# Hand-over from attention to the first gate/up pass, and the start of each following unit's input quantisation

A Trainium2 kernel in raw Bass, reviewed for correctness before it was run.

## The reference

~~~python
import numpy as np
import jax
import jax.numpy as jnp
def _softmax(x, axis=-1):
    return jax.nn.softmax(x, axis=axis)
def _gelu(x):
    return jax.nn.gelu(x, approximate=True)
def _silu(x):
    return jax.nn.silu(x)
def _sigmoid(x):
    return jax.nn.sigmoid(x)
def _layernorm(x, axis=-1, eps=1e-05):
    m = jnp.mean(x, axis=axis, keepdims=True)
    v = jnp.var(x, axis=axis, keepdims=True)
    return (x - m) / jnp.sqrt(v + eps)
def _scatter_add(tgt, idx, src, axis=0):
    return tgt.at[idx].add(src)
def _segment_sum(src, seg, n):
    return jax.ops.segment_sum(src, seg, n)
kernel_name = 'mk_flamingo_gated_d1_seqx_r4_b1c8b3'
def setup_inputs(seed: int=0):
    np.random.seed(seed)
    _w = jnp.asarray
    def _rec_inputs():
        import jax
        import jax.numpy as jnp
        _rk = jax.random.key(seed)
        x = 7.22e-05 + 1 * jax.random.normal(jax.random.fold_in(_rk, 1), (16, 128, 512), jnp.float32)
        _lenS = 128 - jax.random.randint(jax.random.fold_in(_rk, 7), (16,), 0, max(1, 128 // 4) + 1, jnp.int32)
        _lenS2 = 128 - jax.random.randint(jax.random.fold_in(_rk, 8), (16,), 0, max(1, 128 // 4) + 1, jnp.int32)
        _ctx_512P = jax.random.normal(jax.random.fold_in(_rk, 11), (16, 16, 128), jnp.float32)
        _ctx_512c = jax.random.dirichlet(jax.random.fold_in(_rk, 511), 0.3 * jnp.ones((16,), jnp.float32), (16, 128))
        _ctx_512t = jnp.einsum('bsk,bkd->bsd', _ctx_512c, _ctx_512P)
        _ctx_512t = _ctx_512t * jax.lax.rsqrt(jnp.mean(jnp.square(_ctx_512t)) + 1e-12) * 0.953939
        ctx_512 = -0.000514642 + 1.00011 * (_ctx_512t + 0.3 * jax.random.normal(jax.random.fold_in(_rk, 611), (16, 128, 128), jnp.float32))
        _g = jax.random.normal(jax.random.fold_in(_rk, 9001), (2, 1), jnp.float32)
        _g = jnp.sign(_g) * jnp.maximum(jnp.abs(_g), 1.0) + (_g == 0) * 1.0
        g_xattn = _g[0]
        g_ffn = _g[1]
        return (x, ctx_512, g_xattn, g_ffn)
    x, ctx_512, g_xattn, g_ffn = _rec_inputs()
    def _L0_xattn_setup():
        import jax, jax.numpy as jnp
        import numpy as np
        import math
        NUM_Q_HEADS = 32
        NUM_KV_HEADS = 8
        key = jax.random.key(seed)
        k1, k2, k3 = jax.random.split(key, 3)
        B, S, E = (2, 512, 512)
        kv_E = NUM_KV_HEADS * (E // NUM_Q_HEADS)
        q = jax.random.normal(k1, (B, S, E), dtype=jnp.float32)
        k = jax.random.normal(k2, (B, S, kv_E), dtype=jnp.float32)
        v = jax.random.normal(k3, (B, S, kv_E), dtype=jnp.float32)
        return {'q': q, 'k': k, 'v': v}
    _L0_xattn_all = _L0_xattn_setup()
    _L0_xattn_in = {k: v for k, v in _L0_xattn_all.items() if k in ()}
    del _L0_xattn_all
    def _L0_ffn_setup():
        import jax, jax.numpy as jnp
        import numpy as np
        EPS = 1e-05
        def fwht(x):
            orig_shape = x.shape
            n = orig_shape[-1]
            x = x.reshape(-1, n)
            h = 1
            while h < n:
                x = x.reshape(-1, n // (2 * h), 2, h)
                a, b = (x[:, :, 0, :], x[:, :, 1, :])
                x = jnp.stack([a + b, a - b], axis=2).reshape(-1, n)
                h *= 2
            return (x * (1.0 / np.sqrt(n))).reshape(orig_shape)
        def act_quant(x):
            scale = 127.0 / jnp.clip(jnp.max(jnp.abs(x), axis=-1, keepdims=True), EPS)
            q = jnp.clip(jnp.round(x * scale), -128.0, 127.0) / scale
            return x + jax.lax.stop_gradient(q - x)
        def weight_quant(w):
            scale = jnp.clip(jnp.mean(jnp.abs(w)), EPS)
            q = jnp.clip(jnp.round(w / scale), -1.0, 1.0) * scale
            return w + jax.lax.stop_gradient(q - w)
        def h_bitlinear(x, w):
            xq = act_quant(fwht(x))
            wq = weight_quant(w)
            return jnp.einsum('bsh,oh->bso', xq, wq)
        key = jax.random.key(seed)
        k1, k2, k3, k4 = jax.random.split(key, 4)
        H, I = (512, 2048)
        B, S = (2, 512)
        hidden_states = jax.random.normal(k1, (B, S, H), dtype=jnp.float32)
        w_gate = jax.random.normal(k2, (I, H), dtype=jnp.float32) * 0.02
        w_up = jax.random.normal(k3, (I, H), dtype=jnp.float32) * 0.02
        w_down = jax.random.normal(k4, (H, I), dtype=jnp.float32) * 0.02
        return {'hidden_states': hidden_states, 'w_gate': w_gate, 'w_up': w_up, 'w_down': w_down}
    _L0_ffn_all = _L0_ffn_setup()
    _L0_ffn_in = {k: v for k, v in _L0_ffn_all.items() if k in ('w_gate', 'w_up', 'w_down')}
    del _L0_ffn_all
    return {'x': x, 'ctx_512': ctx_512, 'g_xattn': g_xattn, 'g_ffn': g_ffn, 'L0_ffn_w_gate': _L0_ffn_in['w_gate'], 'L0_ffn_w_up': _L0_ffn_in['w_up'], 'L0_ffn_w_down': _L0_ffn_in['w_down']}
def reference(x, ctx_512, g_xattn, g_ffn, L0_ffn_w_gate, L0_ffn_w_up, L0_ffn_w_down):
    import jax
    import jax.numpy as jnp
    def _L0_xattn_ref(q, k, v):
        import jax, jax.numpy as jnp
        import numpy as np
        import math
        NUM_Q_HEADS = 32
        NUM_KV_HEADS = 8
        B, S, E = q.shape
        H, KV = (NUM_Q_HEADS, NUM_KV_HEADS)
        D = E // H
        G = H // KV
        scale = math.sqrt(D)
        qh = q.reshape(B, S, KV, G, D).transpose(0, 2, 3, 1, 4)
        kh = k.reshape(B, S, KV, D).transpose(0, 2, 1, 3)
        vh = v.reshape(B, S, KV, D).transpose(0, 2, 1, 3)
        scores = jnp.einsum('bkgsd,bktd->bkgst', qh, kh) / scale
        weights = jax.nn.softmax(scores, axis=-1)
        out = jnp.einsum('bkgst,bktd->bkgsd', weights, vh)
        return out.transpose(0, 3, 1, 2, 4).reshape(B, S, E)
    def _L0_ffn_ref(hidden_states, w_gate, w_up, w_down):
        import jax, jax.numpy as jnp
        import numpy as np
        EPS = 1e-05
        def fwht(x):
            orig_shape = x.shape
            n = orig_shape[-1]
            x = x.reshape(-1, n)
            h = 1
            while h < n:
                x = x.reshape(-1, n // (2 * h), 2, h)
                a, b = (x[:, :, 0, :], x[:, :, 1, :])
                x = jnp.stack([a + b, a - b], axis=2).reshape(-1, n)
                h *= 2
            return (x * (1.0 / np.sqrt(n))).reshape(orig_shape)
        def act_quant(x):
            scale = 127.0 / jnp.clip(jnp.max(jnp.abs(x), axis=-1, keepdims=True), EPS)
            q = jnp.clip(jnp.round(x * scale), -128.0, 127.0) / scale
            return x + jax.lax.stop_gradient(q - x)
        def weight_quant(w):
            scale = jnp.clip(jnp.mean(jnp.abs(w)), EPS)
            q = jnp.clip(jnp.round(w / scale), -1.0, 1.0) * scale
            return w + jax.lax.stop_gradient(q - w)
        def h_bitlinear(x, w):
            xq = act_quant(fwht(x))
            wq = weight_quant(w)
            return jnp.einsum('bsh,oh->bso', xq, wq)
        gate = h_bitlinear(hidden_states, w_gate)
        up = h_bitlinear(hidden_states, w_up)
        return h_bitlinear(jax.nn.silu(gate) * up, w_down)
    x = x + jnp.tanh(g_xattn[0]) * _L0_xattn_ref(_layernorm(x, axis=-1), ctx_512, ctx_512)
    x = x + jnp.tanh(g_ffn[0]) * _L0_ffn_ref(_layernorm(x, axis=-1), L0_ffn_w_gate, L0_ffn_w_up, L0_ffn_w_down)
    return x
_drawn_inputs = setup_inputs
def setup_inputs(seed=0):
    import zlib
    import numpy as np
    out = dict(_drawn_inputs(seed))
    spreads = {}
    factors = {}
    for name, (base, spread) in spreads.items():
        noise = np.random.default_rng([zlib.crc32(name.encode()), seed]).standard_normal(out[name].shape)
        drawn = base * np.exp(spread * noise) if base else spread * noise
        out[name] = jnp.asarray(drawn.astype(out[name].dtype))
    for name, factor in factors.items():
        out[name] = (out[name] * factor).astype(out[name].dtype)
    return out
~~~

## The kernel before

This version passed the check below.

Parts that the change does not touch are left out, as marked.

~~~python
from contextlib import ExitStack
import concourse.bass as bass
from concourse import mybir
F32 = mybir.dt.float32
F32R = mybir.dt.float32r
BF16 = mybir.dt.bfloat16
ALU = mybir.AluOpType
ACT = mybir.ActivationFunctionType
AX_X = mybir.AxisListType.X
P = 128
NB = 16
E = 512
NKV, G, D = 8, 4, 16
NH = NKV * G
HALF = NH // 2
ROWS = 2 * D
SLOT = 32
QUARTERS = 4
LEAD = 7
CHUNK = 4
I = 2048
NC = I // P
NJ = E // P
UB = 4
NU = NB // UB
UT = UB * P
T8 = P // NC
NG = UT // T8
NCH = 12
NGU = 8
GS = 3
CH = 2048
EPS = 1e-5
MAGIC = 12582912.0
C_E = float(E) ** -0.5
C_I = float(I) ** -0.5
QMAX = 127.0
# ... lines 38 to 54 left out
def flamingo_block(nc, x, k_t, v, w, gates, ident, had, had16, g_mask, g_mask_t, t_mask, out):
    with ExitStack() as ctx:
        def sb(name, shape, dt):
            return ctx.enter_context(nc.sbuf_tensor(name, shape, dt))
        sems = {}
        def sem(name):
            if name not in sems:
                sems[name] = ctx.enter_context(nc.semaphore(name))
            return sems[name]
        ps = ctx.enter_context(nc.psum_tensor("ps", [P, 8, 512], F32))
        x_all = sb("x_all", [P, NB, E], F32)
        wst = sb("wst", [P, 25600], F32)
        with nc.sbuf_tensor("reg", [P, 16384], F32) as reg:
            pass
        y_split = nc.sbuf_tensor("y_split", [P, 8, 512], F32R)
# ... lines 70 to 75 left out
        DOWN_AT = (14336, 15360, 0, 2048, 1024, 4096, 5120, 6144)
        RAW_AT = (0, 1, 2, 3, 4, 5, 6, 11, 12, 13, 14, 15, 7, 8, 9, 10)
# ... lines 78 to 110 left out
        X = wst[:, 12288:20480].rearrange("p (g c t) -> p g c t", g=NG, c=NC)
# ... lines 112 to 116 left out
        RING = 4
# ... lines 118 to 120 left out
        Z = reg_rest[:, 4096:12288].rearrange("p (g a) -> p g a", g=NG)
# ... lines 122 to 160 left out
        C_BANKS = 2
        M_BANK = ps[:, 6, 0:256].bitcast(BF16)
        LONE = QUARTERS * NB - 6
# ... lines 164 to 169 left out
        FIRST_TURN, FIRST_HAD, SECOND_TURN = (0, 3, 6, 9), (2, 5, 8, 11), (6, 9, 12, 15)
        INPUT_PEAK, INPUT_ROUND = {3: 0, 6: 1, 9: 2, 12: 3}, {4: 0, 7: 1, 10: 2, 13: 3}
        PEAKS = {5: 0, 8: 1, 11: 2}
        Y_BANKS, Z_BANKS = (4, 5, 3), (6, 7)
        LAST_DVE, LAST_ACT = (0, 2, 4, 6), (1, 3, 5, 7)
        AHEAD = 11
        KEPT_FILL = {14: (11, 16)}
        LAST_PEAKS = {5: 0, 7: 1, 9: 2, 11: 3, 13: 4, 14: 5}
        KEPT_OUT = {3: 1, 5: 2, 6: 3}
        DOWN_TO, KEPT_TO, LAST_TO = (7, 4, 5, 2), (0, 1, 2, 6), (7, 0, 1, 2)
        ABS_DVE = {b: (3 * b,) for b in range(5)}
        ABS_ACT = {**{b: (3 * b + 1, 3 * b + 2) for b in range(5)}, 5: (15,)}
        SHIFT = {7: (0, 1), 8: (2,), 9: (3, 4), 10: (5,), 11: (6, 7), 12: (8,), 13: (9, 10), 14: (11,), 15: (12, 13)}
        SIGN = {8: (0, 1), 9: (2,), 10: (3, 4), 11: (5,), 12: (6, 7), 13: (8,), 14: (9, 10), 15: (11,)}
        SIGN_LAST = {3: 21, 5: 22, 7: 23}
        SIGN_LATE = {2: 12, 3: 13, 5: 14, 6: 15}
        DOWN_ACT, DOWN_DVE = {0: 16, 1: 18, 4: 20, 5: 22}, {0: 17, 2: 19, 4: 21, 5: 23}
        EARLY_TURN = {7: 0, 9: 1, 11: 2, 13: 3}
        EARLY_HAD = {8: 0, 10: 1, 12: 2, 14: 3}
        EARLY_SECOND = {9: 0, 11: 1, 13: 2, 15: 3}
        MIDDLE = 6
        FIRST_DMA = 5
        SECOND_UNIT = {13: (0, 1), 15: (2, 3)}
        FRONTS = {5: 0, 7: 1, 9: 2, 11: 3}
        EARLY = range(7, 14)
        G_PLACE = 5
        ROUND_ACT = {9: 0, 11: 1}
        G_BANKS = (0, 2)
        U_BANKS = (1, 3, 6)
        T_BANK = ps[:, 7, :]
        O_BANK = ps[:, 6, :]
        def had_bank(b):
            return O_BANK if b in EARLY else T_BANK
        block = ctx.enter_context(nc.Block())
        def attention(step):
            for b in range(17):
                step(b)
        def exists(n):
            return 0 <= n < NB
        def m_count(n):
            return 16 * len(range(FIRST_DMA + (n - FIRST_DMA) % 2, n + 1, 2))
        def m_ready(eng, n):
            if n < FIRST_DMA:
                eng.wait_ge(sem("mt_done"), n + 1)
            else:
                eng.wait_ge(sem(f"m_in{n % 2}"), m_count(n))
        @block.sync
        def _(sp):
            def load_keys(c, heads=range(NKV)):
                for kv in heads:
                    i, a = kv % 4, kv // 4
                    sp.dma_start(kpad[c % 2][32 * i + D * a:32 * i + D * a + D, :, a, :],
                                 k_t.rearrange("(d k) (b t) -> k d b t", k=NKV, b=NB)[kv, :, CHUNK * c:CHUNK * c + CHUNK, :]
# ... lines 223 to 259 left out
            def turn_maxima(n):
                sp.wait_ge(sem("ms"), 5 * n + 5)
                sp.wait_ge(sem("cols_done"), QUARTERS * (n - 1))
                sp.dma_start_transpose(m_t[n % 2].rearrange("p (g q) -> p g q", g=G), m_parts).then_inc(sem(f"m_in{n % 2}"), 16)
            def more_keys(c):
                sp.wait_ge(sem("cols_done"), QUARTERS * CHUNK * (c - 1))
                load_keys(c)
                sp.wait_ge(sem("v_set"), c)
                load_values(c)
            more_keys(2)
            for b in range(FIRST_DMA - 1, NB):
                if b == 8:
                    more_keys(3)
                if b == 12:
                    sp.wait_ge(sem("cols_done"), 3 * CHUNK * QUARTERS)
                    sp.wait_ge(sem("pv_done"), 2 * 3 * CHUNK)
                    load_down(18)
# ... lines 277 to 279 left out
                if exists(b + 1):
                    turn_maxima(b + 1)
            sp.wait_ge(sem("cols_done"), NB * QUARTERS)
            sp.wait_ge(sem("v_set"), NB // CHUNK)
            sp.wait_ge(sem("tq_done"), NB)
# ... lines 285 to 315 left out
        def _(pool):
            pool.memset(ones_f[:, :], 1.0).then_inc(sem("ones_set"), 1)
            pool.memset(mhalf[:, :], -0.5).then_inc(sem("mhalf_set"), 1)
            pool.memset(m_magic[:, :], -MAGIC).then_inc(sem("mhalf_set"), 1)
# ... lines 320 to 362 left out
            def split_max(n):
                if not exists(n):
                    return
                pool.wait_ge(sem("max_done"), 2 * (QUARTERS * n + QUARTERS))
                if n > FIRST_DMA:
                    pool.wait_ge(sem(f"m_in{(n - 1) % 2}"), m_count(n - 1))
# ... lines 369 to 373 left out
                ones = ones_f[:, 0:NH].rearrange("p (g i a) -> p g i a", g=G, i=4)
                pool.tensor_tensor(part[0], nm, ones, ALU.mult).then_inc(step, 1)
                pool.wait_ge(step, base + 1)
                pool.tensor_tensor(m_rest, nm, part[0], ALU.subtract).then_inc(step, 1)
                pool.wait_ge(step, base + 2)
                pool.tensor_tensor(part[1], m_rest, ones, ALU.mult).then_inc(step, 1)
                pool.wait_ge(step, base + 3)
                pool.tensor_tensor(m_rest, m_rest, part[1], ALU.subtract).then_inc(step, 1)
                pool.wait_ge(step, base + 4)
                pool.tensor_tensor(part[2], m_rest, ones, ALU.mult).then_inc(step, 1)
            def add_attention(n, kvh):
                if not exists(n):
                    return
                pool.wait_ge(sem("fin_done"), 2 * n + kvh + 1)
                xv = x_all[:, n, :].rearrange("p (d h) -> p d h", d=D)[:, :, HALF * kvh:HALF * kvh + HALF]
                pool.tensor_tensor(xv, xv, att[kvh], ALU.add).then_inc(sem(f"x1_done{kvh}"), 1)
# ... lines 390 to 405 left out
            def early_scales(tb):
                pool.wait_ge(sem("f_c"), 4 * tb + 4)
                reach(pool, sem("f_t2"), tb)
                pool.tensor_scalar(diag[:, :], ident_f[:, :], f_max[:, 4:5], None, ALU.mult).then_inc(sem("f_dg"), 1)
                pool.tensor_scalar(m8_first[:, tb, :], t8m[:, :], f_max[:, 5:6], None, ALU.mult).then_inc(sem("f_dg"), 1)
            def butterflies(tb):
# ... lines 412 to 420 left out
                pool.tensor_tensor(x4[:, :, 1, :], b4[:, :, 0, :], b4[:, :, 1, :], ALU.subtract).then_inc(sem("f_b2"), 1)
            def step(b):
                split_max(b + 1)
                rsqrt_q(b + 4)
# ... lines 425 to 492 left out
        def _(pe):
# ... lines 494 to 539 left out
            def column_pair(b, j):
                c, a = QUARTERS * b + j, j // 2
                if c == LONE:
                    pe.wait_ge(sem("max_done"), 2 * QUARTERS * NB)
                for k in range(2):
                    pe.wait_ge(sem("exp_done"), c + k - (1 if c + k == LONE else 2))
                    for m, i in enumerate((2 * k, 2 * k + 1)):
                        pe.matmul(ps[:, column_bank(c + k) + m, :], kpad[b // CHUNK % 2][strip(i), b % CHUNK, a, :],
# ... lines 548 to 554 left out
            def weigh(n, kvh):
                if not exists(n):
                    return
                if kvh == 0 and n % CHUNK == 0:
                    pe.wait_ge(sem("v_set"), n // CHUNK + 1)
                pe.wait_ge(sem("exp_done"), QUARTERS * n + 2 * kvh + 2)
                reach(pe, sem("oev_done"), 2 * n + kvh)
                if kvh == 0 and n in EARLY_HAD and n in EARLY:
                    pe.wait_ge(sem("f_hc"), EARLY_HAD[n] + 1)
                if kvh == 0 and n in EARLY_TURN:
                    pe.wait_ge(sem("f_xt"), EARLY_TURN[n] + 1)
                if kvh == (1 if n in EARLY else 0) and exists(n + 3):
                    pe.wait_ge(sem("qt_done"), n + 4)
                if kvh == 1 and n + 1 < FIRST_DMA:
                    pe.wait_ge(sem("mt_done"), n + 2)
                if kvh == 1 and n == MIDDLE:
                    pe.wait_ge(sem("wsum_done"), 1)
                for l in range(4):
                    last = pe.matmul(O_BANK[SLOT * l:SLOT * l + SLOT, :], v_pad[n // CHUNK % 2][:, n % CHUNK, 4 * kvh + l, :],
                                     probs[:, 4 * kvh + l, :], start=True, stop=True, tile_position=(0, SLOT * l))
                last.then_inc(sem("pv_done"), 1)
            def turn_out(n, kvh):
                if not exists(n):
                    return
                pe.wait_ge(sem("oev_done"), 2 * n + kvh + 1)
                reach(pe, sem("fin_done"), 2 * n + kvh)
                if kvh == 0 and n + 1 in EARLY_HAD and n + 1 not in EARLY:
                    pe.wait_ge(sem("f_hc"), EARLY_HAD[n + 1] + 1)
                if kvh == 1 and n + 1 in EARLY_SECOND:
                    pe.wait_ge(sem("f_sg"), EARLY_SECOND[n + 1] + 1)
                for g in range(G):
                    last = pe.transpose(T_BANK[:, P * g:P * g + P], o_t[kvh][:, P * g:P * g + P], ident_f[:, :])
                last.then_inc(sem("to_done"), 1)
            def partial_sums():
                pe.wait_ge(sem("oev_done"), 2 * MIDDLE + 1)
                pe.wait_ge(sem("abs_act"), 11)
                pe.wait_ge(sem("abs_dve"), 5)
                pe.matmul(O_BANK[:, 256:256 + 2 * NGU], ones_f[:, :], part[:, 0:2 * NGU], start=True, stop=True
                          ).then_inc(sem("psum_done"), 1)
            def turn_max(n):
                if n == MIDDLE + 1:
                    partial_sums()
                if n >= FIRST_DMA:
                    return
                pe.wait_ge(sem("ms"), 5 * n + 5)
                if n == 0:
                    pe.wait_ge(sem("identb_set"), 1)
                if n > 0:
                    pe.wait_ge(sem("oev_done"), 2 * n - 1)
                else:
                    pe.wait_ge(sem("qt_done"), 3)
                for g in range(G):
                    last = pe.transpose(M_BANK[:, P * g:P * g + P], m_parts[:, P * g:P * g + P], ident_b[:, :])
                last.then_inc(sem("tm_done"), 1)
            def turn_queries(n):
# ... lines 610 to 613 left out
                else:
                    pe.wait_ge(sem("qn_done") if n < 4 else sem("qp_done"), n if n < 4 else n - 3)
                if n == 3:
                    pe.wait_ge(sem("mt_done"), 1)
# ... lines 618 to 621 left out
                elif n > 3:
                    pe.wait_ge(sem("oev_done"), 2 * (n - 3) + (1 if n - 3 in EARLY else 0))
                for j in range(NJ):
                    last = pe.transpose(O_BANK[:, P * j:P * j + P], q_norm[n % 2][:, P * j:P * j + P], ident_f[:, :])
                last.then_inc(sem("tq_done"), 1)
            def early_turn(b):
                tb = EARLY_TURN[b]
                pe.wait_ge(sem("f_b2"), 2 * tb + 2)
                pe.wait_ge(sem("oev_done"), 2 * b)
                for j in range(NJ):
                    last = pe.transpose(O_BANK[:, P * j:P * j + P], xn_first[tb][:, P * j:P * j + P], ident_f[:, :])
                last.then_inc(sem("f_t1"), 1)
            def early_had(b):
                tb = EARLY_HAD[b]
                if tb == 0:
                    pe.wait_ge(sem("const_in"), 16 * 5)
                pe.wait_ge(sem("f_xt"), tb + 1)
                if b in EARLY:
                    pe.wait_ge(sem("oev_done"), 2 * b)
                else:
                    pe.wait_ge(sem("fin_done"), 2 * b - 2)
                for j in range(NJ):
                    last = pe.matmul(had_bank(b)[:, P * j:P * j + P], xn_t[:, P * j:P * j + P], had_f[:, :], start=True, stop=True)
                last.then_inc(sem("f_h"), 1)
            def early_second(b):
                tb = EARLY_SECOND[b]
                pe.wait_ge(sem("f_dg"), 2 * tb + 2)
                pe.wait_ge(sem("fin_done"), 2 * b - 1)
                pe.matmul(T_BANK[:, 256:256 + P], ones_f[:, :], diag[:, :], start=True, stop=True).then_inc(sem("f_t2"), 1)
            def early_groups():
                pe.wait_ge(sem("f_dg"), 2 * UB)
                for tb in range(UB):
                    last = pe.matmul(ps[0:NG, G_PLACE, 0:T8], gm[:, (UB - 1 - tb) * (P // T8):(UB - 1 - tb) * (P // T8) + NG],
                                     m8_first[:, tb, :], start=(tb == 0), stop=(tb == UB - 1))
                last.then_inc(sem("gm_done"), 1)
            def last_steps():
                b = NB - 2
                quarter(b, 0)
                weigh(b - 1, 1)
                early_had(b)
                quarter(b, 1)
                turn_out(b - 1, 0)
                column_pair(b, 2)
                weigh(b, 0)
                turn_out(b - 1, 1)
                b = NB - 1
                column_pair(b, 0)
                weigh(b - 1, 1)
                turn_out(b - 1, 0)
                column_pair(b, 2)
                weigh(b, 0)
                early_second(b)
                turn_out(b - 1, 1)
            def step(b):
                quarter(b, 0)
                weigh(b - 1, 1)
# ... lines 678 to 694 left out
            def down_sum():
                pe.wait_ge(sem("fin_done"), 2 * NB)
                pe.wait_ge(sem("abs_act"), 11 + 4)
                pe.wait_ge(sem("abs_dve"), 5 + 4)
                pe.matmul(T_BANK[:, 0:8], ones_f[:, :], part[:, 2 * NGU:2 * NCH], start=True, stop=True).then_inc(sem("wsum_pe"), 1)
            def first_turn(n, tb):
                reach(pe, sem("f_b2"), n.times(2, 2))
                reach(pe, sem("f_xt"), n.times(1))
# ... lines 703 to 712 left out
            def second_turn(n, tb):
# ... lines 714 to 719 left out
                pe.matmul(ps[0:NG, 2, 384 + T8 * tb:384 + T8 * tb + T8], gm[:, (UB - 1 - tb) * (P // T8):(UB - 1 - tb) * (P // T8) + NG], m8u[:, :],
                          start=True, stop=True).then_inc(sem("f_t2"), 1)
            turn_queries(0)
            spin(3)
            quarter(-2, 1)
            quarter(-2, 2)
            quarter(-2, 3)
            quarter(-1, 0)
            turn_queries(1)
            spin(2)
            quarter(-1, 1)
            spin(1)
            quarter(-1, 2)
            spin(1)
            quarter(-1, 3)
            turn_queries(2)
            spin(2)
            turn_max(0)
            spin(4)
            for b in range(NB - 2):
                step(b)
            last_steps()
            def batch(u, tb):
                return Index(u.reg, UB * u.const + tb, UB)
            def quantise_input(u, step):
                for tb in range(UB):
                    if step == FIRST_TURN[tb]:
                        first_turn(batch(u, tb), tb)
                    if step == FIRST_HAD[tb]:
                        first_had(batch(u, tb))
                    if step == SECOND_TURN[tb]:
                        second_turn(batch(u, tb), tb)
            def rows(u, chain, ob, m, name, banks, used):
                n = len(banks)
                if ob >= n:
                    pe.wait_ge(sem(used), u.times(NC, ob + 1 - n))
                elif chain is not None and banks[ob] > 5:
                    pe.wait_ge(sem("z_out"), chain.times(16, 16))
                for j in range(NJ):
                    last = pe.matmul(ps[:, banks[ob % n], :], tern_gu[:, ob // 2, m, j, P * (ob % 2):P * (ob % 2) + P],
                                     q1_t[:, j, :], start=(j == 0), stop=(j == NJ - 1))
                last.then_inc(sem(name), 1)
            def gate_up(u, chain=None, first=False):
                for tb in range(UB):
                    reach(pe, sem(f"q1_in{tb}"), u.times(16, 16))
                for ob in range(NC):
                    if ob == 1:
                        reach(pe, sem("f_sg"), u.times(UB, UB))
                        if not first:
                            reach(pe, sem("f_su"), u.times(1, 1))
                    if first and ob == 1:
                        weigh(NB - 1, 1)
                        turn_out(NB - 1, 0)
                    if first and ob == 2:
                        pe.wait_ge(sem("oev_done"), 2 * NB)
                        turn_out(NB - 1, 1)
                        pe.wait_ge(sem("exp_done"), QUARTERS * NB)
                        early_groups()
                    if first and ob == 8:
                        down_sum()
                    if first and ob % 2 == 0:
                        pe.wait_ge(sem("signed"), ob + 2)
                    if ob < NC - 1:
                        rows(u, chain, ob, 0, "g_done", G_BANKS, "gs_done")
                    if chain is not None and ob == 7:
                        chain_back(chain)
                    if ob == NC - 2:
                        rows(u, chain, NC - 1, 0, "g_done", G_BANKS, "gs_done")
                    rows(u, chain, ob, 1, "u_done", U_BANKS, "h_done")
                    if chain is not None and ob == 4:
                        reach_apart(pe, sem("ones_set"),
                                    (sem("mz_done"), chain.times(8, 8)),
                                    (sem("y_low"), chain.times(16, 16)))
                        pe.transpose(ps[0:NG, 4, 0:P], mz[:, :], ident_f[:, :]).then_inc(sem("c_t1"), 1)
            def chain_back(u):
                reach_apart(pe, sem("ones_set"), (sem("c_qs"), u.times(2, 2)))
                pe.transpose(ps[:, 5, 0:NG], diag[0:NG, :], ident_f[0:NG, 0:NG])
                for tb in range(UB):
                    last = pe.matmul(ps[:, 5, NG + T8 * tb:NG + T8 * tb + T8], gmt[:, tb, :], cz[:, 4, :],
                                     start=True, stop=True)
                last.then_inc(sem("c_t2"), 1)
            def transform(u, nxt):
                reach(pe, sem("h_done"), u.times(NC, NC))
                for s in range(18):
                    if s < 16:
                        if s > 2:
                            pe.wait_ge(sem("y_low"), u.times(16, s - 2))
                        for k in range(4):
                            last = pe.matmul(ps[:, Y_BANKS[s % 3], P * k:P * k + P],
                                             X[:, 4 * s + k, :, :].rearrange("p c t -> p (c t)"), had_f[:, :],
                                             start=True, stop=True)
                        last.then_inc(sem("a2_done"), 1)
                    if s > 1:
                        z = s - 2
                        reach(pe, sem("y_low"), u.times(16, z + 1))
                        if z > 1:
                            pe.wait_ge(sem("z_out"), u.times(16, z - 1))
                        elif z == 0:
                            pe.wait_ge(sem("had16_set"), 1)
                            pe.wait_ge(sem("su_kept"), u.times(1, 1))
                        pe.matmul(ps[:, Z_BANKS[z % 2], :], had16_r[:, :], y_high[z % RING],
                                  start=True, stop=False)
                        pe.matmul(ps[:, Z_BANKS[z % 2], :], had16_r[:, :], y_low[z % RING],
                                  start=False, stop=True).then_inc(sem("b2_done"), 1)
                        if nxt is None and z in KEPT_FILL:
                            project_kept(0, *KEPT_FILL[z])
                    if nxt is not None:
# ... lines 827 to 847 left out
            def project_last(u):
                for tb in range(UB):
# ... lines 850 to 854 left out
                    product(LAST_TO[tb], tb, q2_last, 0, NC).then_inc(sem("d_done"), 1)
            pe.wait_ge(sem("exp_done"), QUARTERS * NB - 1)
            pe.wait_ge(sem("max_done"), 2 * QUARTERS * NB)
            gate_up(Index(None, 0), first=True)
            pe.wait_ge(sem("fin_done"), 2 * NB)
            pe.wait_ge(sem("f_su"), 1)
            with pe.Fori(0, NU - 2) as i:
# ... lines 862 to 866 left out
            gate_up(last_u, kept_u)
            pe.wait_ge(sem("gs_done"), last_u.times(NC, NC - 1))
            project_kept(0, 0, AHEAD)
            transform(last_u, None)
# ... lines 871 to 882 left out
        def _(act):
# ... lines 884 to 890 left out
            act.wait_ge(sem("ones_set"), 1)
            act.copy(q_b[:, 0:1], ones_f[:, 0:1]).then_inc(sem("woken"), 1)
            act.wait_ge(sem("ident_in"), 16)
            act.dma_start(x_all[:, 2:4, :], x[2:4].rearrange("b t e -> t b e")).then_inc(sem("x_in0"), 16)
            act.copy(ident_b[:, :], ident_f[:, :]).then_inc(sem("identb_set"), 1)
            def exp(n, j):
                if not exists(n):
# ... lines 898 to 902 left out
                act.activation(probs[:, 2 * j:2 * j + 2, :], ps[:, bank:bank + 2, :], ACT.Exp,
                               scale=D ** -0.5).then_inc(sem("exp_done"), 1)
            def copy_out(n, kvh):
                if not exists(n):
                    return
                act.wait_ge(sem("pv_done"), 2 * n + kvh + 1)
                reach(act, sem("to_done"), 2 * n + kvh - 1)
                act.copy(o_t[kvh], O_BANK).then_inc(sem("oev_done"), 1)
            def copy_max(n):
                if n >= FIRST_DMA:
                    return
                act.wait_ge(sem("tm_done"), n + 1)
                reach(act, sem("cols_done"), QUARTERS * (n - 1))
                act.copy(m_t[n % 2], M_BANK).then_inc(sem("mt_done"), 1)
            def copy_queries(n):
                if not exists(n):
                    return
                act.wait_ge(sem("tq_done"), n + 1)
                reach(act, sem("cols_done"), QUARTERS * (n - 3))
                act.copy(q_t[n % 4], O_BANK).then_inc(sem("qt_done"), 1)
            def absolute(h):
                loaded(act, h)
# ... lines 925 to 943 left out
            def round_had16():
                act.wait_ge(sem("const_in"), 16 * 5)
                act.copy(had16_r.rearrange("p (t c) -> p c t", c=NC), xn_t[:, 0:P].rearrange("p (c t) -> p c t", c=NC)).then_inc(sem("had16_set"), 1)
            def copy_had(b):
                tb = EARLY_HAD[b]
                act.wait_ge(sem("f_h"), tb + 1)
                reach(act, sem("f_qf"), tb)
                act.copy(had_out, had_bank(b)).then_inc(sem("f_hc"), 1)
            def step(b):
                exp(b, 0)
                copy_out(b - 1, 1)
# ... lines 955 to 959 left out
                if b in EARLY_TURN:
                    feed_first(EARLY_TURN[b])
                if b not in EARLY:
                    copy_queries(b + 3)
                halves = ABS_ACT.get(b, ())
                for h in halves[0:1]:
                    absolute(h)
                for h in SIGN.get(b, ())[0:1]:
                    sign(h)
                exp(b, 2)
                copy_out(b, 0)
                if b in EARLY_SECOND:
                    feed_second(EARLY_SECOND[b])
                exp(b, 3)
                if b in EARLY:
                    copy_queries(b + 3)
                copy_max(b + 1)
                for h in halves[1:]:
                    absolute(h)
                for h in SIGN.get(b, ())[1:]:
                    sign(h)
                if b == 6:
                    round_had16()
            def feed_second(tb):
                act.wait_ge(sem("f_t2"), tb + 1)
                act.copy(s_row[:, P * tb:P * tb + P], T_BANK[:, 256:256 + P]).then_inc(sem("f_sg"), 1)
            def feed_first(tb):
                act.wait_ge(sem("f_t1"), tb + 1)
                reach(act, sem("f_h"), tb)
                act.wait_ge(sem("had16_set"), 1)
                act.copy(xn_t, O_BANK).then_inc(sem("f_xt"), 1)
            act.wait_ge(sem("mhalf_set"), 3)
            copy_queries(0)
            act.wait_ge(sem("gates_in"), 16)
            act.activation(tg[:, :], graw[:, :], ACT.Tanh).then_inc(sem("tanh_done"), 1)
            normalise_q(1)
            copy_queries(1)
            normalise_q(2)
            copy_queries(2)
            copy_max(0)
            normalise_q(3)
            attention(step)
            def feed_first(n):
                reach(act, sem("f_t1"), n.times(1, 1))
                reach(act, sem("f_h"), n.times(1))
                act.copy(xn_t, ps[:, 0, :]).then_inc(sem("f_xt"), 1)
            def feed_second(n, tb):
                reach(act, sem("f_t2"), n.times(1, 1))
                act.copy(s_row[:, P * tb:P * tb + P], ps[:, 2, 256:256 + P]).then_inc(sem("f_sg"), 1)
            def apply(u, tb):
                n = batch(u, tb)
# ... lines 1011 to 1014 left out
            def silu(u, ob):
                reach(act, sem("gs_done"), u.times(NC, ob + 1))
                g = gs[ob % GS]
                act.activation(g, g, ACT.Silu).then_inc(sem("silu_done"), 1)
            def batch(u, tb):
                return Index(u.reg, UB * u.const + tb, UB)
            def input_pieces(u, s):
# ... lines 1022 to 1028 left out
            def rounding(u, p):
# ... lines 1030 to 1033 left out
                act.activation(q_z[:, 8 * p:8 * p + 8, :], z, ACT.Identity, bias=m_magic[:, :]).then_inc(sem("rounded_act"), 1)
            def evacuate(u, nxt):
                for s in range(18):
                    if s < 16:
# ... lines 1038 to 1040 left out
                        if s >= RING:
                            act.wait_ge(sem("b2_done"), u.times(16, s - RING + 1))
                        act.copy(y_high[s % RING], ps[:, Y_BANKS[s % 3], :]).then_inc(sem("y_out"), 1)
                    if s > 1:
                        z = s - 2
# ... lines 1046 to 1088 left out
        def _(dve):
# ... lines 1090 to 1129 left out
            def maximum(n, k):
# ... lines 1131 to 1136 left out
                for m in range(2):
                    dve.wait_ge(sem("rows_done"), 2 * r + m + 1)
                    dve.tensor_reduce(neg_max[n % 2][:, g:g + 2, i + m, :],
                                      ps[:, row_banks(r) + m, :].rearrange("p (g a t) -> p g a t", g=2, a=2),
                                      AX_X, ALU.max, negate=True).then_inc(sem("max_done"), 1)
            def finish(n, kvh):
                if not exists(n):
                    return
# ... lines 1145 to 1149 left out
                dve.scalar_tensor_tensor(att[kvh], t[:, 0:D, :], tg[:, 0:1], r_sum[:, kvh, :].unsqueeze(1).broadcast_to([P, D, HALF]),
                                         ALU.mult, ALU.mult).then_inc(sem("fin_done"), 1)
            def step(b):
                if b == MIDDLE + 1:
                    middle()
# ... lines 1155 to 1179 left out
            def early_peak(tb):
                dve.wait_ge(sem("f_hc"), tb + 1)
                dve.tensor_reduce(f_max[:, 0:1], had_out, AX_X, ALU.max, apply_absolute_value=True).then_inc(sem("f_c"), 1)
                dve.wait_ge(sem("f_c"), 4 * tb + 1)
                dve.tensor_scalar(f_max[:, 1:2], f_max[:, 0:1], 1.0 / QMAX, EPS / (QMAX * C_E), ALU.mult, ALU.max).then_inc(sem("f_c"), 1)
# ... lines 1185 to 1208 left out
            def down_scale():
                dve.wait_ge(sem("wsum_pe"), 1)
                dve.tensor_reduce(wsum[:, 2:3], T_BANK[:, 0:8], AX_X, ALU.add).then_inc(sem("wsum_done"), 1)
                dve.wait_ge(sem("wsum_done"), 2)
                dve.tensor_scalar(wsc[:, 2:3], wsum[:, 2:3], 1.0 / (E * I), EPS, ALU.mult, ALU.max).then_inc(sem("wsc_done"), 1)
# ... lines 1214 to 1217 left out
                dve.wait_ge(sem("wsd_done"), 1)
            def batch(u, tb):
                return Index(u.reg, UB * u.const + tb, UB)
            def front_statistics(u, tb):
# ... lines 1222 to 1241 left out
            def input_round(u, tb):
# ... lines 1243 to 1246 left out
                dve.tensor_scalar(q_b[:, :], q_int, MAGIC, None, ALU.subtract).then_inc(sem("f_qb"), 1)
                dve.tensor_scalar(diag[:, :], ident_f[:, :], f_max[:, 4:5], None, ALU.mult).then_inc(sem("f_dg"), 1)
                dve.tensor_scalar(m8u[:, :], t8m[:, :], f_max[:, 5:6], None, ALU.mult).then_inc(sem("f_dg"), 1)
            def input_scales(n):
# ... lines 1251 to 1270 left out
            def gate(u, ob):
                reach(dve, sem("g_done"), u.times(NC, ob + 1))
                reach(dve, sem("h_done"), u.times(NC, ob + 1 - GS))
                dve.tensor_tensor(gs[ob % GS], ps[:, G_BANKS[ob % 2], :], s_row, ALU.mult).then_inc(sem("gs_done"), 1)
            def hidden(u, ob):
                reach(dve, sem("silu_done"), u.times(NC, ob + 1))
# ... lines 1277 to 1285 left out
            def peak_of(u, g0, g1):
                reach(dve, sem("z_out"), u.times(16, g1 // 4))
                dve.tensor_reduce(mz[:, g0:g1], Z[:, g0:g1, :], AX_X, ALU.max,
                                  apply_absolute_value=True).then_inc(sem("mz_done"), 1)
            def chain(u):
                c = sem("c_step")
# ... lines 1292 to 1326 left out
            statistics_q(2)
            maximum(0, 1)
            maximum(0, 2)
            maximum(0, 3)
            maximum(1, 0)
            maximum(1, 1)
            statistics_q(3)
            maximum(1, 2)
            for b in range(NB):
                step(b)
            def gates_and_chain(u, prev, more=False):
                reach(dve, sem("a2_done"), u.times(16))
                for ob in range(NC):
                    gate(u, ob)
                    if ob == 1 and prev is None:
                        dve.wait_ge(sem("signed"), 12)
                    if prev is not None and ob == 7:
                        chain_end(prev)
                    if ob > 0:
                        hidden(u, ob - 1)
                    if prev is None:
                        if ob in DOWN_DVE:
                            absolute(DOWN_DVE[ob])
                        if ob == 0:
                            finish(NB - 1, 0)
                        if ob == 1:
                            finish(NB - 1, 1)
                            dve.wait_ge(sem("gm_done"), 1)
                            dve.tensor_copy(su[:, 0, :], ps[0:NG, G_PLACE, 0:T8]).then_inc(sem("f_su"), 1)
                        if ob == 8:
                            down_scale()
                    else:
                        if ob < 3:
                            peak(prev, 5 + ob)
                        if ob == 5:
                            chain(prev)
                        if 12 <= ob < 14:
                            rounding(prev, ob - 10)
                        if more and ob >= 14:
                            rounding(prev, ob - 10)
                hidden(u, NC - 1)
            gates_and_chain(Index(None, 0), None)
            dve.wait_ge(sem("x1_done0"), NB)
            dve.wait_ge(sem("x1_done1"), NB)
            with dve.Fori(0, NU - 2) as i:
                keep_scales(Index(i, 0))
                split_and_inputs(Index(i, 0), Index(i, 1))
                gates_and_chain(Index(i, 1), Index(i, 0), more=True)
                rounding(Index(i, 0), 6)
                rounding(Index(i, 0), 7)
# ... lines 1377 to 1434 left out
def kernel(**inputs):
# ... lines 1436 to 1461 left out
    args = [nc.dram_tensor(n, a.shape, mybir.dt.from_np(a.dtype), kind="ExternalInput").ap()
            for n, a in arrays.items()]
    out = nc.dram_tensor("out", (NB, P, E), F32, kind="ExternalOutput").ap()
# ... lines 1465 to 1468 left out
~~~

## The change

The change removes tensor-engine stalls at two hand-overs. The scale broadcast of the fourth early batch moves from the shared transpose bank to bank 3, which the score columns have vacated by then, so the transposes of `turn_out(14, 1)` no longer wait for that broadcast to be copied out. Inside the unit loop, the first transpose of the next unit is issued before the wait for the hidden products, once bank 0 has been drained. The vector engine also finishes the first attention half of the last batch before it takes a weight half's absolute sum.

~~~diff
--- before.py
+++ after.py
@@ -197,8 +197,10 @@
         G_BANKS = (0, 2)
         U_BANKS = (1, 3, 6)
         T_BANK = ps[:, 7, :]
         O_BANK = ps[:, 6, :]
+        def second_bank(tb):
+            return T_BANK if tb < UB - 1 else ps[:, 3, :]
         def had_bank(b):
             return O_BANK if b in EARLY else T_BANK
         block = ctx.enter_context(nc.Block())
         def attention(step):
@@ -579,9 +581,9 @@
                 pe.wait_ge(sem("oev_done"), 2 * n + kvh + 1)
                 reach(pe, sem("fin_done"), 2 * n + kvh)
                 if kvh == 0 and n + 1 in EARLY_HAD and n + 1 not in EARLY:
                     pe.wait_ge(sem("f_hc"), EARLY_HAD[n + 1] + 1)
-                if kvh == 1 and n + 1 in EARLY_SECOND:
+                if kvh == 1 and n + 1 in EARLY_SECOND and n + 1 < NB - 1:
                     pe.wait_ge(sem("f_sg"), EARLY_SECOND[n + 1] + 1)
                 for g in range(G):
                     last = pe.transpose(T_BANK[:, P * g:P * g + P], o_t[kvh][:, P * g:P * g + P], ident_f[:, :])
                 last.then_inc(sem("to_done"), 1)
@@ -645,10 +647,13 @@
                 last.then_inc(sem("f_h"), 1)
             def early_second(b):
                 tb = EARLY_SECOND[b]
                 pe.wait_ge(sem("f_dg"), 2 * tb + 2)
-                pe.wait_ge(sem("fin_done"), 2 * b - 1)
-                pe.matmul(T_BANK[:, 256:256 + P], ones_f[:, :], diag[:, :], start=True, stop=True).then_inc(sem("f_t2"), 1)
+                if b < NB - 1:
+                    pe.wait_ge(sem("fin_done"), 2 * b - 1)
+                else:
+                    pe.wait_ge(sem("exp_done"), QUARTERS * NB - 2)
+                pe.matmul(second_bank(tb)[:, 256:256 + P], ones_f[:, :], diag[:, :], start=True, stop=True).then_inc(sem("f_t2"), 1)
             def early_groups():
                 pe.wait_ge(sem("f_dg"), 2 * UB)
                 for tb in range(UB):
                     last = pe.matmul(ps[0:NG, G_PLACE, 0:T8], gm[:, (UB - 1 - tb) * (P // T8):(UB - 1 - tb) * (P // T8) + NG],
@@ -742,9 +747,9 @@
             def batch(u, tb):
                 return Index(u.reg, UB * u.const + tb, UB)
             def quantise_input(u, step):
                 for tb in range(UB):
-                    if step == FIRST_TURN[tb]:
+                    if tb > 0 and step == FIRST_TURN[tb]:
                         first_turn(batch(u, tb), tb)
                     if step == FIRST_HAD[tb]:
                         first_had(batch(u, tb))
                     if step == SECOND_TURN[tb]:
@@ -798,8 +803,11 @@
                     last = pe.matmul(ps[:, 5, NG + T8 * tb:NG + T8 * tb + T8], gmt[:, tb, :], cz[:, 4, :],
                                      start=True, stop=True)
                 last.then_inc(sem("c_t2"), 1)
             def transform(u, nxt):
+                if nxt is not None:
+                    reach(pe, sem("gs_done"), u.times(NC, NC - 1))
+                    first_turn(batch(nxt, 0), 0)
                 reach(pe, sem("h_done"), u.times(NC, NC))
                 for s in range(18):
                     if s < 16:
                         if s > 2:
@@ -981,9 +989,9 @@
                 if b == 6:
                     round_had16()
             def feed_second(tb):
                 act.wait_ge(sem("f_t2"), tb + 1)
-                act.copy(s_row[:, P * tb:P * tb + P], T_BANK[:, 256:256 + P]).then_inc(sem("f_sg"), 1)
+                act.copy(s_row[:, P * tb:P * tb + P], second_bank(tb)[:, 256:256 + P]).then_inc(sem("f_sg"), 1)
             def feed_first(tb):
                 act.wait_ge(sem("f_t1"), tb + 1)
                 reach(act, sem("f_h"), tb)
                 act.wait_ge(sem("had16_set"), 1)
@@ -1344,12 +1352,12 @@
                         chain_end(prev)
                     if ob > 0:
                         hidden(u, ob - 1)
                     if prev is None:
+                        if ob == 0:
+                            finish(NB - 1, 0)
                         if ob in DOWN_DVE:
                             absolute(DOWN_DVE[ob])
-                        if ob == 0:
-                            finish(NB - 1, 0)
                         if ob == 1:
                             finish(NB - 1, 1)
                             dve.wait_ge(sem("gm_done"), 1)
                             dve.tensor_copy(su[:, 0, :], ps[0:NG, G_PLACE, 0:T8]).then_inc(sem("f_su"), 1)
~~~

## The check

The check is the build for the chip, then a run in the instruction-level simulator with its race detector on. The run must end, and the outputs must be finite and agree with the reference within bounds. The ways it can end:

A. it passes
B. a data race: two accesses to the same memory (SBUF, PSUM or DRAM) that nothing orders, a PSUM bank conflict among them
C. a semaphore race: a wait that different increments can meet, or an increment or clear that is not ordered with a wait and can change what the wait sees
D. deadlock or hang: instructions wait on each other for ever, whether the build finds the cycle, the simulator stops, or the run times out
E. NaN or inf turns up in an output or on the way
F. wrong values: finite, but they differ from the reference by more than the check allows
G. a read of memory that was never written or still holds another tile's data, or an access out of bounds
H. the build refuses the kernel: no space, an operand or instruction that the hardware rules do not allow, or a check of the builder such as low-precision accumulation
I. the chip stops the program with an error

## The review, before the run

**Bank 3 for the fourth broadcast.** `column_bank` is not shown, so its map is inferred.
- From `LONE` = 58 the waits imply three bank pairs: {56, 58, 61}, {59, 62} and {57, 60, 63}.
- `gate_up` needs banks 0 and 1 after `exp_done` 63, so 62 sits in 0–1. `early_groups` waits for 64 before bank 5, so 63 sits in 4–5. That leaves 61 in 2–3.
- `pe.wait_ge(sem("exp_done"), QUARTERS * NB - 2)` is 62, meaning exponentials 0 to 61 are done, so bank 3 is free.
- Its next writer is `U_BANKS[1]` at `ob == 1`, behind `reach(pe, sem("f_sg"), u.times(UB, UB))` = 4. The bank is safe on both sides.

**T_BANK.** `turn_out(14, 1)` still waits for `fin_done` 29. Batch 2's broadcast stays protected, since `turn_out(12, 1)` keeps its `f_sg` wait. `early_had(14)` is covered by `f_hc` 4. Safe.

**`s_row`, the doubtful place.** ACT writes `s_row[:, 384:512]` in `feed_second(3)` and increments `f_sg` to 4. DVE reads all of `s_row` in `gate(u, 0)`, whose only waits are `g_done` 1 and a vacuous `h_done` (1 − 3).
- Before the change, PE waited for `f_sg` 4 inside `turn_out(14, 1)`. That call precedes `rows(u, chain, 0, 0, "g_done", ...)`, so `g_done` 1 implied that the last quarter of `s_row` was written. The wait therefore protected the SBUF row as well as T_BANK.
- Now `n + 1 < NB - 1` is 15 < 15, so that wait is gone. The next `f_sg` wait on PE is at `ob == 1`, after `g_done` 1 has been signalled.
- The remaining waits before row 0 are `exp_done` 63, `max_done` 128, `q1_in0..3` and `signed` 2. On ACT the order is `exp(15, 2)`, `copy_out(15, 0)`, `feed_second(3)`, `exp(15, 3)`. Count 63 therefore comes before the copy, and only 64 would cover it. PE asks for 64 in `weigh(15, 1)`, again at `ob == 1`.
- `oev_done` reaches only 30 in `turn_out(14, 1)`. `q1_in3` follows the quantised rows, which have no visible link to the broadcast copy.
- On DVE, `finish(14, 1)` depends on `to_done` 30, which no longer carries `f_sg`. `signed` 12 is waited for only after `gate(1)`.

No visible path orders the ACT write before the DVE read. Timing is close too. After exponential 62, ACT still has a 512-wide copy and a 128-wide copy to do, while PE needs four 512-column matmuls. A hidden DVE or SP wait could restore the order, but the earlier version had no need of one.

**Early `first_turn` in `transform`.** Bank 0 was last used by gate row 14. `gs_done` ≥ 16u + 15 covers gates 0 to 14, and row 15 is in bank 2. `project_kept` into bank 0 uses the same threshold. The step-0 call is suppressed by `tb > 0`, so `f_t1` counts are unchanged.

**Deadlock there.** The call now precedes the first `a2_done` of the unit. It would hang only if `f_b2` for batch 0 depended on that increment through ACT's `evacuate`. The old schedule placed this turn at step 0, so its input was probably ready earlier. `hidden(u, 15)` needs nothing further from PE.

**DVE reorder.** `finish(15, 0)` needs `turn_out(15, 0)`, which needs `f_sg` 4, `exp_done` 64, `oev_done` 31 and `fin_done` 30. None depends on `absolute(17)`, and `down_sum` waits for `abs_dve` only at `ob == 8`. No cycle.

**`diag`, shapes, numerics.** Pool rewrites `diag` under the unchanged `f_t2` wait. Slices, dtypes and arithmetic are unchanged.

Least trusted: the condition added to the `f_sg` wait in `turn_out`, because of what `gate(u, 0)` reads.

A 25%, B 60%, C 2%, D 5%, E 1%, F 3%, G 3%, H 1%, I 0%.

Forecast: B

## The result

The version failed with a data race.

~~~text
RaceCondition: Single-core race (core 0)
READ(wst) without proper synchronization with prior op WRITE(wst) which is Activation instruction #163, but this READ is only synchronized with Activation instructions through #161.
Prior Instruction I-4209 : ACT TensorCopy wait:S[f_t2]>=4 out=[dt.float32@wst_set+25472:[[25600, 128], [1, 128]]] in=[dt.float32@ps_set+1792:[[4096, 128], [1, 128]]]  update:S[f_sg]++1
Current Instruction I-5494 : DVE TensorTensor wait:S[g_done]>=1 out=[dt.float32@wst_set+21504:[[25600, 128], [1, 512]]] in=[dt.float32@ps_set:[[4096, 128], [1, 512]], dt.float32@wst_set+25088:[[25600, 128], [1, 512]]] op=AluOpType.mult  update:S[gs_done]++1
~~~

## The repair

A later version passed the same check. Against the failing version:

~~~diff
--- before.py
+++ after.py
@@ -1338,18 +1338,20 @@
             maximum(0, 3)
             maximum(1, 0)
             maximum(1, 1)
             statistics_q(3)
             maximum(1, 2)
             for b in range(NB):
                 step(b)
             def gates_and_chain(u, prev, more=False):
                 reach(dve, sem("a2_done"), u.times(16))
+                if prev is None:
+                    dve.wait_ge(sem("f_sg"), UB)
                 for ob in range(NC):
                     gate(u, ob)
                     if ob == 1 and prev is None:
                         dve.wait_ge(sem("signed"), 12)
                     if prev is not None and ob == 7:
                         chain_end(prev)
                     if ob > 0:
                         hidden(u, ob - 1)
                     if prev is None:
~~~

## Why

**The lines.** The cause is the narrowed condition in `turn_out`:

`if kvh == 1 and n + 1 in EARLY_SECOND and n + 1 < NB - 1:`

With `NB` = 16, the call for n = 14, kvh = 1 used to wait for `f_sg` at `EARLY_SECOND[15] + 1` = 4. Now 15 < 15 is false and the wait is gone. The broadcast had moved to bank 3, so `T_BANK` no longer needed that wait. It also carried a second order, for the SBUF row `s_row`.

**Reading the message.**
- The write reads `ps_set+1792`, which is 3 × 512 + 256, bank 3 from column 256. It waits for `f_t2` 4 and increments `f_sg`. This is `feed_second(3)`.
- Its output starts at 25472. The reader's row starts at 25088, and the difference is 384, so the write is `s_row[:, 384:512]`.
- The reader waits for `g_done` 1, takes bank 0 and all 512 columns from 25088, multiplies, and increments `gs_done`. This is `gate(u, 0)` of the first unit.

**The order that was lost.** On PE, `turn_out(14, 1)` is in `last_steps`, ahead of `gate_up`. The first `g_done` comes from `rows` at `ob == 0`. In the old version that increment came after PE had seen `f_sg` 4, so DVE's wait for `g_done` 1 also covered the copy.

After the change the latest ACT count that this path visibly requires is `pe.wait_ge(sem("exp_done"), QUARTERS * NB - 1)`, which is 63. On ACT the order is `exp(15, 2)`, which makes 63, then `copy_out(15, 0)`, `feed_second(3)` and `exp(15, 3)`. If these are consecutive numbered instructions, `exp(15, 2)` is #161 and the copy is #163. That fits "only synchronized with Activation instructions through #161" exactly. The matching of #161 is inferred.

In the first unit only `gate(u, 0)` is exposed. PE still reaches `f_sg` 4 at `ob == 1`, before the second `g_done`, so `gate(u, 1)` and later gates are covered.

**The repair.** `dve.wait_ge(sem("f_sg"), UB)` stands before the loop over `ob`, under `if prev is None:`, so it applies to the first unit only. `UB` is 4, and the fourth increment of `f_sg` is attached to the copy in question. The four early copies are issued in order on ACT. The unit loop's `feed_second` follows them on ACT and needs a fifth `f_t2`, which, as far as the printed code shows, comes after the first `gate_up`. The count 4 can therefore mean only that all four quarters are written.

This is a cure: the reader now waits on the write itself. It also keeps the purpose of the change, since PE still does not wait for `f_sg` 4 before `turn_out(14, 1)`.

The wait closes no cycle that the printed code shows. `feed_second(3)` follows `early_second(15)` and `weigh(15, 0)`, both in `last_steps`, and neither asks for anything from DVE's gate loop. The repaired version ran to the end.

**What has nothing to do with it.** The repair leaves the move to bank 3, the early `first_turn` in `transform` and the swap of `finish` and `absolute` as they were, and it passed. The swap stands after `gate(u, ob)` in both versions.

**Not settled.** Which waits order `s_row` in later units lies in lines left out; the passing run found nothing there. Restoring the PE wait in `turn_out` should also order the pair, at the price of the stall; not run against this version.

## On a chip

It would be a real hazard on a chip: the Trainium skill's architecture overview says that the engines run in parallel, synchronise only through semaphores, and that unsynchronised access to the same memory is a real hazard. If DVE got there first, `gate(u, 0)` would scale the fourth batch's 128 columns by old bytes of `s_row`, giving wrong values that nothing in the printed kernel reports. How often the timing would allow that is not run.

## The review in hindsight

The review forecast B and named the exact pair that the tool reported: `feed_second(3)` on ACT against `gate(u, 0)` on DVE, over `s_row[:, 384:512]`.

The deciding step was to ask what else the removed wait protected. It did not stop at `T_BANK`, the bank named in the same change, and noted that "The wait therefore protected the SBUF row as well as T_BANK."

It then counted what was left on the path to `g_done` 1: `exp_done` 63 stops at `exp(15, 2)`, two steps short of the copy. The tool's #161 against #163 agrees with that count. It also saw correctly that the `f_sg` wait at `ob == 1` comes too late for row 0.

Its clearances of bank 3, of the early `first_turn` and of the DVE reorder are borne out by the repaired version, which kept all three and passed. The bank map was marked as inferred. No real flaw shows.

## What to carry to other kernels

When a change moves a buffer and drops the wait that guarded it, list every later reader that leaned on that wait, including readers on a third engine that inherited it through another semaphore. Here a PE wait kept for a PSUM bank also ordered an ACT write and a DVE read of an SBUF row. Count the remaining waits against the writer's program order: 63 exponentials stop just short of the copy, and the 64th is issued after it. The repair here put the wait on the reader, on the semaphore that the write itself increments; with such a wait, check that no other increments can meet its count.
